# Final layer norm: order of the Vector, Scalar and output-DMA work over the five output pieces

A Trainium2 kernel in raw Bass, reviewed for correctness before it was run.

## The reference

~~~python
import numpy as np
import jax
import jax.numpy as jnp
def _softmax(x, axis=-1):
    return jax.nn.softmax(x, axis=axis)
def _gelu(x):
    return jax.nn.gelu(x, approximate=True)
def _silu(x):
    return jax.nn.silu(x)
def _sigmoid(x):
    return jax.nn.sigmoid(x)
def _layernorm(x, axis=-1, eps=1e-05):
    m = jnp.mean(x, axis=axis, keepdims=True)
    v = jnp.var(x, axis=axis, keepdims=True)
    return (x - m) / jnp.sqrt(v + eps)
def _scatter_add(tgt, idx, src, axis=0):
    return tgt.at[idx].add(src)
def _segment_sum(src, seg, n):
    return jax.ops.segment_sum(src, seg, n)
kernel_name = 'mk_seq_postln_d1_jaxref_r8_0838ae'
def setup_inputs(seed: int=0):
    np.random.seed(seed)
    _w = jnp.asarray
    def _L0_attn_setup():
        import jax, jax.numpy as jnp
        import numpy as np
        MAX_LR = 0.01
        NS_A, NS_B, NS_C = (3.4445, -4.775, 2.0315)
        def newtonschulz5(G, steps=5, eps=1e-07):
            transpose = G.shape[-2] > G.shape[-1]
            X = jnp.swapaxes(G, -2, -1) if transpose else G
            X = X / (jnp.linalg.norm(X, axis=(-2, -1), keepdims=True) + eps)
            for _ in range(steps):
                A = X @ jnp.swapaxes(X, -2, -1)
                Bm = NS_B * A + NS_C * (A @ A)
                X = NS_A * X + Bm @ X
            return jnp.swapaxes(X, -2, -1) if transpose else X
        def _reference_tuple_inner(tokens, wq, wk, wv, wo, w_lr, w_target, w_gates, rms_w):
            N = tokens.shape[1]
            scale = wq.shape[-1] ** (-0.5)
            eps = jnp.finfo(tokens.dtype).eps
            t = tokens * jax.lax.rsqrt(jnp.mean(tokens * tokens, -1, keepdims=True) + eps) * rms_w
            gates = jnp.swapaxes(jax.nn.sigmoid(t @ w_gates), -2, -1)[..., None]
            q = jnp.einsum('bnd,hde->bhne', t, wq)
            k = jnp.einsum('bnd,hde->bhne', t, wk)
            v = jnp.einsum('bnd,hde->bhne', t, wv)
            score = jnp.einsum('bhie,bhje->bhij', q, k) * scale
            causal_mask = jnp.triu(jnp.ones((N, N), bool), 1)
            score = jnp.where(causal_mask, -jnp.finfo(score.dtype).max, score)
            attn = jax.nn.softmax(score, axis=-1)
            out = jnp.einsum('bhij,bhje->bhie', attn, v) * gates
            pred_values = jnp.einsum('bhne,hed->bnd', out, wo)
            tv = t[:, 1:] @ w_target
            tv = (tv - tv.mean(-1, keepdims=True)) * jax.lax.rsqrt(tv.var(-1, keepdims=True) + 1e-05)
            ts = t[:, :-1]
            pv = pred_values[:, :-1]
            o = out[:, :, :-1]
            g = gates[:, :, :-1]
            a = attn[:, :, :-1, :-1]
            qs, ks_, vs = (q[:, :, :-1], k[:, :, :-1], v[:, :, :-1])
            lrs = jax.nn.sigmoid(ts @ w_lr) * MAX_LR
            lr, mlr = (lrs[..., 0], lrs[..., 1])
            error = tv - pv
            dout = jnp.einsum('bnd,hed->bhne', error, wo)
            du = dout * g
            delta = jnp.sum(dout * o, -1, keepdims=True)
            dv = jnp.einsum('bhij,bhie->bhje', a, du)
            dattn = jnp.einsum('bhje,bhie->bhij', vs, du)
            dscore = scale * a * (dattn - delta)
            dq = jnp.einsum('bhje,bhij->bhie', ks_, dscore)
            dk = jnp.einsum('bhie,bhij->bhje', qs, dscore)
            t_qk = ts * lr[..., None]
            t_v = ts * mlr[..., None]
            o_wo = o * mlr[:, None, :, None]
            dwq = jnp.einsum('bhie,bid->bhde', dq, t_qk)
            dwk = jnp.einsum('bhje,bjd->bhde', dk, t_qk)
            dwv = jnp.einsum('bhje,bjd->bhde', dv, t_v)
            dwo = jnp.einsum('bnd,bhne->bhed', error, o_wo)
            dwv = newtonschulz5(dwv)
            dwo = newtonschulz5(dwo)
            return (pred_values, dwq, dwk, dwv, dwo)
        key = jax.random.key(seed)
        ks = jax.random.split(key, 9)
        B, N, D, H, DH = (4, 128, 128, 8, 64)
        s = D ** (-0.5)
        return {'tokens': jax.random.normal(ks[0], (B, N, D), jnp.float32), 'wq': jax.random.normal(ks[1], (H, D, DH), jnp.float32) * s, 'wk': jax.random.normal(ks[2], (H, D, DH), jnp.float32) * s, 'wv': jax.random.normal(ks[3], (H, D, DH), jnp.float32) * s, 'wo': jax.random.normal(ks[4], (H, DH, D), jnp.float32) * s, 'w_lr': jax.random.normal(ks[5], (D, 2), jnp.float32) * 0.02, 'w_target': jax.random.normal(ks[6], (D, D), jnp.float32) * 0.02, 'w_gates': jax.random.normal(ks[7], (D, H), jnp.float32) * 0.02, 'rms_w': jnp.ones((D,), jnp.float32)}
    _L0_attn_in = _L0_attn_setup()
    def _L0_ffn_setup():
        import jax, jax.numpy as jnp
        import numpy as np
        B, T, D = (2, 128, 128)
        E = 16
        H = 256
        K = 2
        HS = H * 2
        key = jax.random.key(seed)
        ks = jax.random.split(key, 16)
        s = 0.02
        f32 = jnp.float32
        return {'x': jax.random.normal(ks[0], (B, T, D), f32), 'Wg': jax.random.normal(ks[1], (D, E), f32) * s, 'W1': jax.random.normal(ks[2], (E, D, H), f32) * s, 'b1': jax.random.normal(ks[3], (E, H), f32) * s, 'W11': jax.random.normal(ks[4], (E, D, H), f32) * s, 'b11': jax.random.normal(ks[5], (E, H), f32) * s, 'W2': jax.random.normal(ks[6], (E, H, D), f32) * s, 'b2': jax.random.normal(ks[7], (E, D), f32) * s, 'Ws1': jax.random.normal(ks[8], (D, HS), f32) * s, 'bs1': jax.random.normal(ks[9], (HS,), f32) * s, 'Ws11': jax.random.normal(ks[10], (D, HS), f32) * s, 'bs11': jax.random.normal(ks[11], (HS,), f32) * s, 'Ws2': jax.random.normal(ks[12], (HS, D), f32) * s, 'bs2': jax.random.normal(ks[13], (D,), f32) * s}
    _L0_ffn_in = _L0_ffn_setup()
    _d = {'L0_attn_tokens': _L0_attn_in['tokens'], 'L0_attn_wq': _L0_attn_in['wq'], 'L0_attn_wk': _L0_attn_in['wk'], 'L0_attn_wv': _L0_attn_in['wv'], 'L0_attn_wo': _L0_attn_in['wo'], 'L0_attn_w_lr': _L0_attn_in['w_lr'], 'L0_attn_w_target': _L0_attn_in['w_target'], 'L0_attn_w_gates': _L0_attn_in['w_gates'], 'L0_attn_rms_w': _L0_attn_in['rms_w'], 'L0_ffn_Wg': _L0_ffn_in['Wg'], 'L0_ffn_W1': _L0_ffn_in['W1'], 'L0_ffn_b1': _L0_ffn_in['b1'], 'L0_ffn_W11': _L0_ffn_in['W11'], 'L0_ffn_b11': _L0_ffn_in['b11'], 'L0_ffn_W2': _L0_ffn_in['W2'], 'L0_ffn_b2': _L0_ffn_in['b2'], 'L0_ffn_Ws1': _L0_ffn_in['Ws1'], 'L0_ffn_bs1': _L0_ffn_in['bs1'], 'L0_ffn_Ws11': _L0_ffn_in['Ws11'], 'L0_ffn_bs11': _L0_ffn_in['bs11'], 'L0_ffn_Ws2': _L0_ffn_in['Ws2'], 'L0_ffn_bs2': _L0_ffn_in['bs2']}
    _x0 = _d['L0_attn_tokens']
    _d['L0_attn_tokens'] = jax.random.normal(jax.random.fold_in(jax.random.key(seed), 1), (1, 2048, 128), dtype=_x0.dtype)
    del _x0
    return _d
def reference(L0_attn_tokens, L0_attn_wq, L0_attn_wk, L0_attn_wv, L0_attn_wo, L0_attn_w_lr, L0_attn_w_target, L0_attn_w_gates, L0_attn_rms_w, L0_ffn_Wg, L0_ffn_W1, L0_ffn_b1, L0_ffn_W11, L0_ffn_b11, L0_ffn_W2, L0_ffn_b2, L0_ffn_Ws1, L0_ffn_bs1, L0_ffn_Ws11, L0_ffn_bs11, L0_ffn_Ws2, L0_ffn_bs2):
    def _L0_attn_ref(tokens, wq, wk, wv, wo, w_lr, w_target, w_gates, rms_w):
        import jax, jax.numpy as jnp
        import numpy as np
        MAX_LR = 0.01
        NS_A, NS_B, NS_C = (3.4445, -4.775, 2.0315)
        def newtonschulz5(G, steps=5, eps=1e-07):
            transpose = G.shape[-2] > G.shape[-1]
            X = jnp.swapaxes(G, -2, -1) if transpose else G
            X = X / (jnp.linalg.norm(X, axis=(-2, -1), keepdims=True) + eps)
            for _ in range(steps):
                A = X @ jnp.swapaxes(X, -2, -1)
                Bm = NS_B * A + NS_C * (A @ A)
                X = NS_A * X + Bm @ X
            return jnp.swapaxes(X, -2, -1) if transpose else X
        def _reference_tuple_inner(tokens, wq, wk, wv, wo, w_lr, w_target, w_gates, rms_w):
            N = tokens.shape[1]
            scale = wq.shape[-1] ** (-0.5)
            eps = jnp.finfo(tokens.dtype).eps
            t = tokens * jax.lax.rsqrt(jnp.mean(tokens * tokens, -1, keepdims=True) + eps) * rms_w
            gates = jnp.swapaxes(jax.nn.sigmoid(t @ w_gates), -2, -1)[..., None]
            q = jnp.einsum('bnd,hde->bhne', t, wq)
            k = jnp.einsum('bnd,hde->bhne', t, wk)
            v = jnp.einsum('bnd,hde->bhne', t, wv)
            score = jnp.einsum('bhie,bhje->bhij', q, k) * scale
            causal_mask = jnp.triu(jnp.ones((N, N), bool), 1)
            score = jnp.where(causal_mask, -jnp.finfo(score.dtype).max, score)
            attn = jax.nn.softmax(score, axis=-1)
            out = jnp.einsum('bhij,bhje->bhie', attn, v) * gates
            pred_values = jnp.einsum('bhne,hed->bnd', out, wo)
            tv = t[:, 1:] @ w_target
            tv = (tv - tv.mean(-1, keepdims=True)) * jax.lax.rsqrt(tv.var(-1, keepdims=True) + 1e-05)
            ts = t[:, :-1]
            pv = pred_values[:, :-1]
            o = out[:, :, :-1]
            g = gates[:, :, :-1]
            a = attn[:, :, :-1, :-1]
            qs, ks_, vs = (q[:, :, :-1], k[:, :, :-1], v[:, :, :-1])
            lrs = jax.nn.sigmoid(ts @ w_lr) * MAX_LR
            lr, mlr = (lrs[..., 0], lrs[..., 1])
            error = tv - pv
            dout = jnp.einsum('bnd,hed->bhne', error, wo)
            du = dout * g
            delta = jnp.sum(dout * o, -1, keepdims=True)
            dv = jnp.einsum('bhij,bhie->bhje', a, du)
            dattn = jnp.einsum('bhje,bhie->bhij', vs, du)
            dscore = scale * a * (dattn - delta)
            dq = jnp.einsum('bhje,bhij->bhie', ks_, dscore)
            dk = jnp.einsum('bhie,bhij->bhje', qs, dscore)
            t_qk = ts * lr[..., None]
            t_v = ts * mlr[..., None]
            o_wo = o * mlr[:, None, :, None]
            dwq = jnp.einsum('bhie,bid->bhde', dq, t_qk)
            dwk = jnp.einsum('bhje,bjd->bhde', dk, t_qk)
            dwv = jnp.einsum('bhje,bjd->bhde', dv, t_v)
            dwo = jnp.einsum('bnd,bhne->bhed', error, o_wo)
            dwv = newtonschulz5(dwv)
            dwo = newtonschulz5(dwo)
            return (pred_values, dwq, dwk, dwv, dwo)
        return _reference_tuple_inner(tokens, wq, wk, wv, wo, w_lr, w_target, w_gates, rms_w)[0]
    def _L0_ffn_ref(x, Wg, W1, b1, W11, b11, W2, b2, Ws1, bs1, Ws11, bs11, Ws2, bs2):
        import jax, jax.numpy as jnp
        import numpy as np
        B, T, D = (2, 128, 128)
        E = 16
        H = 256
        K = 2
        HS = H * 2
        b, t, d = x.shape
        xf = x.reshape(b * t, d)
        n = xf.shape[0]
        logits = xf @ Wg
        _, topi = jax.lax.top_k(logits, K)
        mask = jnp.zeros((n, E), bool).at[jnp.arange(n)[:, None], topi].set(True)
        gates = jax.nn.softmax(jnp.where(mask, logits, -jnp.inf), axis=-1)
        y = jnp.zeros_like(xf)
        for e in range(E):
            h = jax.nn.silu(xf @ W1[e] + b1[e]) * (xf @ W11[e] + b11[e])
            y = y + (h @ W2[e] + b2[e]) * gates[:, e, None]
        z = jax.nn.silu(xf @ Ws1 + bs1) * (xf @ Ws11 + bs11) @ Ws2 + bs2
        return (y + z).reshape(b, t, d)
    x = L0_attn_tokens
    x = _layernorm(x + _L0_attn_ref(x, L0_attn_wq, L0_attn_wk, L0_attn_wv, L0_attn_wo, L0_attn_w_lr, L0_attn_w_target, L0_attn_w_gates, L0_attn_rms_w), axis=-1)
    x = _layernorm(x + _L0_ffn_ref(x, L0_ffn_Wg, L0_ffn_W1, L0_ffn_b1, L0_ffn_W11, L0_ffn_b11, L0_ffn_W2, L0_ffn_b2, L0_ffn_Ws1, L0_ffn_bs1, L0_ffn_Ws11, L0_ffn_bs11, L0_ffn_Ws2, L0_ffn_bs2), axis=-1)
    return x
_drawn_inputs = setup_inputs
def setup_inputs(seed=0):
    import zlib
    import numpy as np
    out = dict(_drawn_inputs(seed))
    spreads = {'L0_attn_rms_w': (1.0, 0.2)}
    factors = {'L0_attn_w_gates': 3.623,
     'L0_ffn_Wg': 3.939,
     'L0_ffn_W1': 8.0,
     'L0_ffn_b1': 8.0,
     'L0_ffn_W11': 8.0,
     'L0_ffn_b11': 8.0,
     'L0_ffn_W2': 8.0,
     'L0_ffn_b2': 16.855,
     'L0_ffn_Ws1': 4.847,
     'L0_ffn_bs1': 8.0,
     'L0_ffn_Ws11': 4.813,
     'L0_ffn_bs11': 8.0,
     'L0_ffn_Ws2': 4.802,
     'L0_ffn_bs2': 11.93}
    for name, (base, spread) in spreads.items():
        noise = np.random.default_rng([zlib.crc32(name.encode()), seed]).standard_normal(out[name].shape)
        drawn = base * np.exp(spread * noise) if base else spread * noise
        out[name] = jnp.asarray(drawn.astype(out[name].dtype))
    for name, factor in factors.items():
        out[name] = (out[name] * factor).astype(out[name].dtype)
    return out
~~~

## The kernel before

This version passed the check below.

Parts that the change does not touch are left out, as marked.

~~~python
import concourse.bass as bass
from concourse import mybir
from contextlib import ExitStack
def attention_moe_layer(nc, tokens, wq, wk, wv, wo, w_gates, rms_w, Wg, W1, b1, W11, b11, W2, b2,
                        Ws1, bs1, Ws11, bs11, Ws2, bs2, out):
    f32, f32r, bf16 = mybir.dt.float32, mybir.dt.float32r, mybir.dt.bfloat16
    i32, u32 = mybir.dt.int32, mybir.dt.uint32
    ALU, ACT, X = mybir.AluOpType, mybir.ActivationFunctionType, mybir.AxisListType.X
    P = 128
    N, D = tokens.shape[1], tokens.shape[2]
    HEADS, DH = wq.shape[0], wq.shape[2]
    E, H = W1.shape[0], W1.shape[2]
    HS = Ws1.shape[1]
    NT = N // P
    PAIRS = HEADS // 2
    BANK = 512
    BT = BANK // P
    NC = N // BANK
    TOPK = 2
    UP = 2 * H
    HB = H // P
    SB = HS // P
    SLOT_TILES = TOPK * N // P + E
    SLOTS = SLOT_TILES - 1
    REGION = N // P
    SORTED = (E + 1) * N
    HALF = NT // 2
    XB = 6
    WB = 3
    YB = 4
    IDS = 8
    UPB = UP + UP // P
    WALL = UPB + HB * D
    GT8 = P // E
    RMS_EPS = 2.0 ** -23
    LN_EPS = 1e-5
    SCALE = DH ** -0.5
    MASKED = -1e30
    ORDER = list(range(0, NT, 2)) + list(reversed(range(1, NT, 2)))
    chunks = [[(c, min(BANK, (t + 1) * P - c * BANK)) for c in range(t // BT + 1)] for t in ORDER]
    GROUPS = 2 * sum(len(c) for c in chunks)
    PROJECTIONS = 3 * NC
    FILLS = GROUPS + PROJECTIONS
    KQ_FILLS = PROJECTIONS - NC
    FREED = FILLS - NC
    RING = 4
    K, Q, V = range(3)
# ... lines 48 to 56 left out
    NORM_ORDER = sorted(range(NC), key=lambda c: max(s for s in range(NT) if ORDER[s] // BT == c))
    summed = [max(s for s in range(NT) if ORDER[s] // BT == c) + 1 for c in range(NC)]
    n0, n1, n2, n3 = NORM_ORDER
    PIECES = ((0, 2), (2, 6), (6, 10), (10, 14), (14, 16))
    LAST = len(PIECES) - 1
    WARM = 6
    WARM_END = 3
    SETS = (range(n0 * BT, (n0 + 1) * BT), range(n1 * BT, (n1 + 1) * BT), range(n3 * BT, (n2 + 1) * BT))
    assert [len(t) for t in SETS] == [BT, BT, HALF] and n2 == n3 + 1 and n0 == n1 + 1
    ROUTE_FILLS = 3
    EARLY_TILES = 1
    PACED_FROM = (0, SB + 2, 2 * SB + BT)
# ... lines 69 to 72 left out
    PLACE = {"scores": -0.15, "turn": 1.0, "times_v": 0.77, "times_wo": 0.6, "project": 0.0, "scale": 1.0}
    ACT_LAG = {"scores": 0.1, "turn": -0.3, "times_v": -0.15, "project": -0.3}
    DVE_LAG = {"turn": -0.2, "times_v": -0.4, "times_wo": 0.2}
    def pair_units(last, lag, scaled=False):
        placed = []
        for s in range(NT + 3):
# ... lines 79 to 91 left out
            for k, units in enumerate(stages):
                for i, x in enumerate(units):
                    place = s + (i + PLACE.get(x[0], 0.5)) / len(units) + lag.get(x[0], 0.0)
                    if x[0] == "scale" and x[4] == 1:
                        place -= 0.2
                    placed.append((place, s, k, i, x))
# ... lines 98 to 100 left out
    def ending(units, tail):
        cut = units.index(unit("scores", NT - 1, 1, 0, 2 * P)) + 1
        assert set(units[cut:]) <= set(tail) and not set(tail) & set(units[:cut])
        return units[:cut] + tail
    def ahead(units, after, x):
# ... lines 106 to 111 left out
    START = [("project", w, 0, c, 0) for w, c in ((K, 0), (Q, 0), (K, 1), (Q, 1), (V, 0), (K, 2), (Q, 2), (V, 1),
# ... lines 113 to 119 left out
    PE_UNITS = [pair_units(False, {}),
# ... lines 121 to 123 left out
    ACT_UNITS = [pair_units(False, ACT_LAG),
# ... lines 125 to 127 left out
    DVE_UNITS = [pair_units(False, DVE_LAG, True),
# ... lines 129 to 135 left out
    ROWS = len(long_rows)
# ... lines 137 to 140 left out
    start_fill_of = numbered(START, ("project",))
    high_of = {x: n for n, x in enumerate(x for x in PE_UNITS[0] if x[0] == "project" and x[1] != V)}
    start_high_of = {x: n for n, x in enumerate(x for x in START if x[1] != V)}
    def started(*unit):
        return unit, start_fill_of[unit], start_fill_of[unit]
    assert len(fill_of) == FILLS and FILLS % RING == 0 and PROJECTIONS % RING == 0
    assert all(x[:2] == ("project", V) for x, n in fill_of.items() if n >= FREED)
    ctx = ExitStack()
    with ctx:
        def sb(name, shape, dt, stack=ctx):
            return stack.enter_context(nc.sbuf_tensor(name, shape, dt))
        def sem(name):
            return ctx.enter_context(nc.semaphore(name))
# ... lines 154 to 183 left out
        tri_b = sb("tri_b", [P, P], bf16)
        bn = sb("bn", [P, NT, 6], f32)
        mv = sb("mv", [P, NT, 2], f32)
        rstd = sb("rstd", [P, 2, NT], f32)
        shift = sb("shift", [P, NT], f32)
# ... lines 189 to 257 left out
        x_sorted = nc.dram_tensor("x_sorted", (SORTED, D + 2), f32, kind="Internal").ap()
        y_rows = nc.dram_tensor("y_rows", (TOPK * N + SORTED, D), f32, kind="Internal").ap()
        def bank(name):
            return ctx.enter_context(nc.psum_tensor(name, [P, BANK], f32))
# ... lines 262 to 270 left out
        def sum_bank(t):
            a, b = PIECES[LAST]
            if t >= a:
                return (ps_t[0], ps_t[1])[2 * (t - a) // (b - a)], (t - a) % ((b - a) // 2)
            i = max(i for i in range(LAST) if PIECES[i][0] <= t)
            return ps_s[i], t - PIECES[i][0]
        def sum_of(t):
            bank, n = sum_bank(t)
            return bank[:, n * D:(n + 1) * D]
# ... lines 280 to 325 left out
        ONE = 1
# ... lines 327 to 329 left out
        def _(sp):
# ... lines 331 to 365 left out
            sp.dma_start(ws_up[:, 1, :], Ws11).then_inc(shw_in, 16)
            sp.dma_start(ws_down[:, :, :], Ws2.rearrange("(m p) d -> p m d", p=P)).then_inc(shw_in, 16)
            sp.wait_ge(zero_set, 2)
            view = x_sorted.rearrange("(g n p) d -> g p n d", p=P, n=BT)
            numbers = x_sorted.rearrange("(r n p) d -> r p n d", p=P, n=REGION)
            def empty_groups(groups):
                for g in groups:
                    sp.dma_start(view[g, :, :, 0:D + 1], zeros[:, :].rearrange("p (n d) -> p n d", d=D + 1)).then_inc(zfill, 16)
            empty_groups(range(groups // 2))
            for p in range(PAIRS - 1):
                for x in PE_UNITS[0]:
                    if x[:2] == ("project", K):
                        k_across(x, p * KQ_FILLS + (KQ_FILLS + high_of[x]),
                                 p * FREED + (KQ_FILLS + fill_of[x] + ONE), k_twice)
                if p == 0:
                    empty_groups(range(groups // 2, groups))
                if p == 1:
                    with nc.allow_non_contiguous_dma("one number of each row, 136 KB"):
                        for r in range(E + 1):
                            sp.dma_start(numbers[r, :, :, D + 1].bitcast(i32),
                                         empty_row[:, r * REGION:(r + 1) * REGION]).then_inc(zfill, 16)
            sp.wait_ge(freed, ONE + KQ_FILLS + (PAIRS - 1) * FREED + GROUPS + ROUTE_FILLS)
            sp.dma_start(w_all[:, :, 0:H], W1.rearrange("e d h -> d e h")).then_inc(moe_in, 16)
            sp.dma_start(w_all[:, :, H:UP], W11.rearrange("e d h -> d e h")).then_inc(moe_in, 16)
            for m in range(HB):
                sp.dma_start(w_all[:, :, UPB + m * D:UPB + (m + 1) * D],
                             W2[:, m * P:(m + 1) * P, :].rearrange("e p d -> p e d")).then_inc(moe_in, 16)
            regs = [[sp.alloc_register(f"first_row{k}{i}") for i in range(IDS)] for k in range(2)]
            first_rows = [[], []]
            def load_rows(r):
                sp.load(regs[r % 2], row_i[0:1, r * IDS:(r + 1) * IDS])
                first_rows[r % 2][:] = [sp.snap(reg, min_val=0, max_val=SORTED - P) for reg in regs[r % 2]]
            sp.wait_ge(table_ready, 1)
            load_rows(0)
            sp.wait_ge(scattered, 16 * TOPK * NT)
            for n in range(SLOTS):
                if n % IDS == 1 and n // IDS + 1 < SLOT_TILES // IDS:
                    load_rows(n // IDS + 1)
                if n >= XB:
                    sp.wait_ge(xgT_psum, n - XB + 1)
                    sp.wait_ge(row_noted, n - XB + 1)
                at = first_rows[n // IDS % 2][n % IDS]
                sp.dma_start(xg[:, n % XB, :], x_sorted[bass.ds(at, P), :]).then_inc(xg_in[n % XB], 16)
            for b in range(YB):
                sp.wait_ge(y_out[b], 16 * len(range(b, SLOTS, YB)))
            pairs = y_rows[0:TOPK * N, :].rearrange("(p n k) d -> p n (k d)", p=P, k=TOPK)
            results = out[0].rearrange("(n p) d -> p n d", p=P)
            for i, (a, b) in enumerate(PIECES):
                sp.dma_start(yg[:, a:b, :, :].rearrange("p n k d -> p n (k d)"), pairs[:, a:b, :]).then_inc(yg_in[i], 16)
            for i in (*range(LAST - 1), LAST, LAST - 1):
                a, b = PIECES[i]
                if i == LAST:
                    sp.wait_ge(fin_last, 1)
                else:
                    sp.wait_ge(fin_ready, i + 1)
                sp.dma_start(results[:, a:b, :], x_acc[:, a:b, :]).then_inc(out_done, 16)
            sp.wait_ge(out_done, 16 * len(PIECES))
        @block.gpsimd
        def _(pool):
            nc.gpsimd.memset(ident[:, :], 0.0).then_inc(pool_step, 1)
            nc.gpsimd.memset(mask[:, :], 0.0).then_inc(pool_step, 1)
            nc.gpsimd.memset(tri_b[:, :], 1.0).then_inc(pool_step, 1)
            pool.wait_ge(pool_step, 3)
            nc.gpsimd.affine_select(out=ident[:, :], in_=ident[:, :], compare_op=ALU.not_equal, fill=1.0,
                                    base=0, pattern=[[-1, P]], channel_multiplier=1).then_inc(ident_set, 1)
            def last_tile(i):
                pool.wait_ge(rms_ready, i + 1)
                t = (i + 1) * BT - 1
                nc.gpsimd.tensor_scalar(xn[:, t, :], x_acc[:, t, :], stat[:, 2, t:t + 1], None, ALU.mult).then_inc(xn_rest, 1)
            last_tile(0)
            nc.gpsimd.affine_select(out=mask[:, BANK - P:BANK], in_=mask[:, BANK - P:BANK], compare_op=ALU.is_ge,
                                    fill=MASKED, base=0, pattern=[[-1, P]], channel_multiplier=1).then_inc(consts, 1)
            last_tile(1)
            last_tile(2)
            nc.gpsimd.affine_select(out=tri_b[:, :], in_=tri_b[:, :], compare_op=ALU.is_gt, fill=0.0,
                                    base=0, pattern=[[1, P]], channel_multiplier=-1).then_inc(consts, 1)
            last_tile(3)
            nc.gpsimd.memset(ones_b[:, :], 1.0).then_inc(consts, 1)
            nc.gpsimd.memset(b2_pad[:, :, :], 0.0).then_inc(b2_set, 1)
            nc.gpsimd.memset(bs2_pad[:, :, :], 0.0).then_inc(b2_set, 1)
            nc.gpsimd.memset(zeros[:, :], 0.0).then_inc(zero_set, 1)
            nc.gpsimd.iota(empty_row[:, :], pattern=[[P, SORTED // P]], base=TOPK * N,
                           channel_multiplier=1).then_inc(zero_set, 1)
            pool.wait_ge(w_in, 32)
            pool.wait_ge(wo_in, 32)
            def project_weights(p):
                for n, w in enumerate((wk_sb, wq_sb)):
                    nc.gpsimd.tensor_copy(wkq_p[:, n, :].rearrange("d (a e) -> d a e", a=2),
                                          w[:, bass.ds(p * 2, 2), :]).then_inc(pair_w, 1)
            def out_weights(p):
                nc.gpsimd.tensor_copy(wo_p[:, :], wo_sb[:, bass.ds(p, 1), :]
                                      .rearrange("d a e -> d (a e)")).then_inc(pair_wo, 1)
            out_weights(0)
            nc.gpsimd.iota(ie[:, :, :], pattern=[[0, NT], [1, E]], base=0, channel_multiplier=0,
                           allow_small_or_imprecise_dtypes=True).then_inc(route_consts, 1)
            nc.gpsimd.iota(it[:, :, :], pattern=[[1, SLOT_TILES], [0, E]], base=0, channel_multiplier=0,
                           allow_small_or_imprecise_dtypes=True).then_inc(route_consts, 1)
            nc.gpsimd.iota(it1[:, :], pattern=[[1, SLOT_TILES]], base=0, channel_multiplier=0,
                           allow_small_or_imprecise_dtypes=True).then_inc(route_consts, 1)
# ... lines 465 to 479 left out
            def gated_sums(p):
                if p == 0:
                    pool.wait_ge(halves_set, 2)
                for s in range(NT):
                    if p == PAIRS - 1 and s == summed[n0] + 2:
                        row_scale(0)
                    if p == PAIRS - 1 and s == summed[n0] + 4:
                        pool.wait_ge(x1_ready, BT)
                        nc.gpsimd.tensor_copy(rows1_n0[:, :, 0:D], rows0[:, n0 * BT:(n0 + 1) * BT, 0:D]).then_inc(rows_early, 1)
# ... lines 489 to 556 left out
        def _(act):
            def project(unit, n, fills, p):
# ... lines 559 to 565 left out
                else:
                    for h in range(2):
                        rows = slice(h * DH, (h + 1) * DH)
                        ins = nc.scalar.activation((k_h, q_hl)[w][h][rows, c * BANK:(c + 1) * BANK],
                                                   ps_s[n % RING][rows, :], ACT.Copy)
                    ins.then_inc(high, 1)
            for w, src in ((K, wk), (Q, wq)):
                act.dma_start(wkq_p[:, w, :].rearrange("d (a e) -> d a e", a=2),
# ... lines 574 to 580 left out
            def first_tiles(i):
                act.wait_ge(rms_ready, i + 1)
                for t in range(i * BT, (i + 1) * BT - 1):
                    ins = nc.scalar.activation(xn[:, t, :], x_acc[:, t, :], ACT.Copy, scale=stat[:, 2, t:t + 1])
                ins.then_inc(xn_ready, 1)
            root(0)
            first_tiles(0)
# ... lines 588 to 608 left out
            def pair(p, units, fill_of):
# ... lines 610 to 632 left out
                for x in units:
                    stage, s, h, c, w = x
                    if stage == "project":
                        project(x, fill_of[x], p * FILLS + (PROJECTIONS + fill_of[x]), p)
                    elif stage == "scores" and (c, w) == chunks[s][-1]:
                        exps(s, h, fill_of[x])
                    elif stage == "turn":
                        move(s, h, c, w)
                    elif stage == "times_v" and (c, w) == pv_groups(s)[-1]:
                        unload(s)
                    elif stage == "turn_x":
# ... lines 644 to 674 left out
                    gate_difference(1)
                    x_across(n2)
                if n == 3:
                    rows_twice(n2)
                if n == 4:
                    x_across(n3)
                if n == 5:
                    rows_twice(n3)
                if n == 6:
                    gates_across(1)
                    gate_difference(2)
                if n == 13:
                    gates_across(2)
            def x_turned(n):
                act.wait_ge(xgT_psum, n + 1)
                nc.scalar.activation(xgT[:, n % 2, :], ps_t[n % 2][:, 0:P], ACT.Copy).then_inc(xgT_ready, 1)
            def y_out_of_psum(n):
                if n >= YB:
                    act.wait_ge(y_out[n % YB], 16 * (n // YB))
                act.wait_ge(row_noted, n + 1)
                act.wait_ge(down_e, n + 1)
                nc.scalar.activation(y_sb[:, n % YB, :], ps_o[n % 2][:, 0:D], ACT.Copy,
                                     scale=row_all[:, n, 0:1].bitcast(f32)).then_inc(y_ready, 1)
            x_turned(0)
            x_turned(1)
            for n in range(SLOTS):
                b = n % 2
                act.wait_ge(w_ready, n + 1)
                act.wait_ge(up_e, n * 2 + 1)
                for m in range(HB):
                    cols = slice(m * P, (m + 1) * P)
                    nc.scalar.activation(sil[:, b, cols], ps_s[2 * b][:, cols], ACT.Silu,
                                         bias=w_now[:, n % WB, UP + m:UP + m + 1]).then_inc(sil_e, 1)
                if n + 2 < SLOTS:
                    x_turned(n + 2)
                if n >= 1:
                    y_out_of_psum(n - 1)
            y_out_of_psum(SLOTS - 1)
            act.preload_act_table(ACT.Sqrt)
            def roots(i):
                a, b = PIECES[i]
                act.wait_ge(fin_var, i + 1)
                nc.scalar.activation(rstd[:, 0, a:b], rstd[:, 1, a:b], ACT.Sqrt).then_inc(fin_std, 1)
            def normed(i):
                act.wait_ge(fin_shift, i + 1)
                for t in range(*PIECES[i]):
                    ins = nc.scalar.activation(x_acc[:, t, :], sum_of(t), ACT.Identity,
                                               bias=shift[:, t:t + 1], scale=rstd[:, 1, t:t + 1])
                ins.then_inc(fin_ready, 1)
            roots(0)
            normed(0)
            roots(1)
            for i in range(2, LAST + 1):
                roots(i)
                normed(i - 1)
        @block.vector
        def _(dve):
            steps = [0]
            def link(ins):
                steps[0] += 1
                ins.then_inc(dve_step, 1)
                dve.wait_ge(dve_step, steps[0])
            def project(unit, n, highs):
                _, w, _, c, _ = unit
                if w != V:
                    dve.wait_ge(high, highs + 1)
                    cols = slice(c * BANK, (c + 1) * BANK)
                    for h in range(2):
                        rows = slice(h * DH, (h + 1) * DH)
                        free = slice((1 - h) * DH, (2 - h) * DH)
                        low = (k_l[h][rows, cols], q_hl[h][free, cols])[w]
                        ins = nc.vector.tensor_tensor(low, ps_s[n % RING][rows, :],
                                                      (k_h, q_hl)[w][h][rows, cols].bitcast(f32), ALU.subtract)
                    ins.then_inc(freed, 1)
            def squares(i):
                dve.wait_ge(x_in[i], 16)
                for t in range(i * BT, (i + 1) * BT):
                    ins = nc.vector.tensor_tensor_reduce(out=xn[:, t, :], in0=x_acc[:, t, :], in1=x_acc[:, t, :],
                                                         scale=1.0 / D, scalar=RMS_EPS, op0=ALU.mult, op1=ALU.add,
                                                         accum_out=stat[:, 0, t:t + 1])
                ins.then_inc(ms_ready, 1)
            def inverse(i):
                cols = slice(i * BT, (i + 1) * BT)
                dve.wait_ge(std_ready, i + 1)
                nc.vector.reciprocal(stat[:, 2, cols], stat[:, 1, cols]).then_inc(rms_ready, 1)
            def weighted(c):
                if c == 0:
                    dve.wait_ge(gw_in, 32)
                dve.wait_ge(xnT_ready, c + 1)
                nc.vector.tensor_scalar(tT[:, c * BANK:(c + 1) * BANK], ps_t[c % 2][:, :], rmsw[:, 0:1], None,
                                        ALU.mult).then_inc(tT_ready, 1)
            def lows(c):
                for w in (K, Q):
                    x = ("project", w, 0, c, 0)
                    project(x, start_fill_of[x], start_high_of[x])
            squares(0)
            inverse(0)
            squares(1)
            squares(2)
            inverse(1)
            inverse(2)
            weighted(0)
            squares(3)
            inverse(3)
# ... lines 779 to 788 left out
            dve.wait_ge(consts, 3)
            def statistics(src, tiles):
                for t in tiles:
                    ins = nc.vector.bn_stats(bn[:, t, :], src(t))
                link(ins)
                for t in tiles:
                    ins = nc.vector.bn_aggr(mv[:, t, :], bn[:, t, :])
                link(ins)
            def norm(stage, c):
                i, tiles, cols = NORM_ORDER.index(c), range(c * BT, (c + 1) * BT), slice(c * BT, (c + 1) * BT)
                if stage == "stats":
                    if c in (n0, n3):
                        done = summed[c]
                        dve.wait_ge(acc_done, (PAIRS - 1) * NT + (ONE + done))
                        nc.vector.bn_stats(bn[:, ORDER[done - 1], :], x_acc[:, ORDER[done - 1], :]).then_inc(seen, 1)
                    dve.wait_ge(seen, summed[c])
                    for t in tiles:
                        ins = nc.vector.bn_aggr(mv[:, t, :], bn[:, t, :])
                    link(ins)
                    nc.vector.tensor_scalar(rstd[:, 1, cols], mv[:, cols, 1], LN_EPS, None, ALU.add).then_inc(var_ready, 1)
                else:
                    dve.wait_ge(ln_rstd, i + 1)
                    for t in tiles:
                        nc.vector.tensor_scalar(rows0[:, t, 0:D], x_acc[:, t, :], mv[:, t, 0:1], rstd[:, 0, t:t + 1],
                                                ALU.subtract, ALU.mult).then_inc(x1_ready, 1)
            def in_set(i):
                return slice(SETS[i][0], SETS[i][-1] + 1)
            def largest_logits(i):
                cols = in_set(i)
                for t in SETS[i]:
                    ins = nc.vector.max(top8[:, t, :], logits[:, t, :])
                link(ins)
                nc.vector.tensor_tensor(gat[:, 0, cols], top8[:, cols, 1], top8[:, cols, 0],
                                        ALU.subtract).then_inc(gate_diff, 1)
# ... lines 823 to 827 left out
            def choose(i):
                cols, tiles = in_set(i), len(SETS[i])
                for t in SETS[i]:
                    ins = nc.vector.max_index(idx8[:, t, :], top8[:, t, :], logits[:, t, :])
                link(ins)
                for k in range(TOPK):
                    ins = nc.vector.tensor_copy(idxf[:, k, cols], idx8[:, cols, k])
                link(ins)
                link(nc.vector.tensor_tensor(hot[:, :, cols, :],
                                             ie[:, cols, :].unsqueeze(1).to_broadcast([P, TOPK, tiles, E]),
# ... lines 838 to 873 left out
            def gates(sets):
                for i in sets:
                    cols = in_set(i)
                    dve.wait_ge(gates_ready, TOPK * (i + 1))
                    for k in range(TOPK):
                        ins = nc.vector.tensor_tensor(gated[:, k, cols], hot[:, k, cols],
                                                      rows(k, cols)[:, :, D].unsqueeze(2).to_broadcast([P, len(SETS[i]), E]),
                                                      ALU.mult)
                link(ins)
                cols = slice(min(SETS[i][0] for i in sets), max(SETS[i][-1] for i in sets) + 1)
                nc.vector.tensor_tensor(gated[:, 0, cols], gated[:, 0, cols], gated[:, 1, cols],
                                        ALU.add).then_inc(gated_ready, 1)
            def pair(p, units, fill_of):
                def scores(s, h, c, w, n):
                    if c == 0 and s >= 2:
                        dve.wait_ge(turned, p * GROUPS + (ONE + group_end(s - 2, h)))
                    dve.wait_ge(fill, p * FILLS + (PROJECTIONS + n + 1))
# ... lines 891 to 897 left out
                    else:
                        nc.vector.tensor_scalar(
                            probs[s % 2][h][:, c * BANK:c * BANK + w], ps_s[n % RING][:, 0:w], -SCALE, None,
                            ALU.mult, ALU.min, accum_out=least).then_inc(freed, 1)
                    if c == len(chunks[s]) - 1 and (s, h) in long_rows:
                        dve.wait_ge(freed, p * FREED + (KQ_FILLS + n + 1 + ONE))
                        nc.vector.tensor_reduce(nmax[:, row], cmin[:, h, 0:c + 1], X, ALU.min).then_inc(row_max, 1)
# ... lines 905 to 929 left out
                def add(s):
                    t = ORDER[s]
                    dve.wait_ge(wo_done, p * NT + (ONE + s + 1))
                    nc.vector.tensor_tensor(x_acc[:, t, :], ps_o[s % 2][:, P:P + D], x_acc[:, t, :],
                                            ALU.add).then_inc(acc_done, 1)
                    if p == PAIRS - 1 and s >= 1 and s != summed[n0]:
                        dve.wait_ge(acc_done, p * NT + (ONE + s))
                        nc.vector.bn_stats(bn[:, ORDER[s - 1], :], x_acc[:, ORDER[s - 1], :]).then_inc(seen, 1)
                for x in units:
                    stage, s, h, c, w = x
# ... lines 940 to 964 left out
            def shared_act(n):
                m = n % SB
                dve.wait_ge(sil_done, n + 1)
                if n // SB >= 2 and m == 0:
                    dve.wait_ge(down_s, n // SB - 1)
                nc.vector.scalar_tensor_tensor(out=act_s[:, n // SB % 2, m, :], in0=up_bank(n, 1)[:, :],
# ... lines 971 to 1026 left out
                elif n == 8:
                    shared_add(0)
                elif n == 9:
                    tiles_of_experts()
                elif n == 10:
                    gates((2,))
                    experts_of_slots()
                elif n == 11:
                    rows_of_slots()
                elif n == 12:
                    shared_add(1)
            dve.wait_ge(moe_in, 16 * (2 + HB))
            regs = [[dve.alloc_register(f"expert_up{k}{i}") for i in range(IDS)] for k in range(2)]
            experts = [[], []]
            def load_experts(r):
                dve.load(regs[r % 2], exp_i[0:1, r * IDS:(r + 1) * IDS])
                experts[r % 2][:] = [dve.snap(reg, min_val=0, max_val=E - 1) for reg in regs[r % 2]]
            def weights_of(n):
                if n >= WB:
                    dve.wait_ge(down_e, n - WB + 1)
                e = experts[n // IDS % 2][n % IDS]
                nc.vector.tensor_copy(w_now[:, n % WB, :], w_all[:, bass.ds(e, 1), :]
                                      .rearrange("p a n -> p (a n)")).then_inc(w_ready, 1)
            dve.wait_ge(expert_ready, 1)
            load_experts(0)
            weights_of(0)
            weights_of(1)
            shared_add(NC - 2)
            shared_add(NC - 1)
            for n in range(SLOTS):
                b = n % 2
                if 1 <= n < SLOTS - 1:
                    weights_of(n + 1)
                dve.wait_ge(up_e, n * 2 + 2)
                if n >= 2:
                    dve.wait_ge(down_e, n - 1)
                for m in range(HB):
                    dve.wait_ge(sil_e, n * HB + (m + 1))
                    cols = slice(m * P, (m + 1) * P)
                    ins = nc.vector.scalar_tensor_tensor(
                        out=hid[:, b, cols], in0=ps_s[2 * b + 1][:, cols],
                        scalar=w_now[:, n % WB, UP + HB + m:UP + HB + m + 1], in1=sil[:, b, cols],
                        op0=ALU.add, op1=ALU.mult)
                ins.then_inc(hid_e, 1)
                if n % IDS == IDS // 2 and n // IDS + 1 < SLOT_TILES // IDS:
                    load_experts(n // IDS + 1)
            def variances(i):
                a, b = PIECES[i]
                dve.wait_ge(summed_up, i + 1)
                statistics(sum_of, range(a, b))
                nc.vector.tensor_scalar(rstd[:, 1, a:b], mv[:, a:b, 1], LN_EPS, None, ALU.add).then_inc(fin_var, 1)
            def shifts(i):
                a, b = PIECES[i]
                dve.wait_ge(fin_std, i + 1)
                link(nc.vector.reciprocal(rstd[:, 1, a:b], rstd[:, 0, a:b]))
                if i < LAST:
                    nc.vector.scalar_tensor_tensor(out=shift[:, a:b], in0=mv[:, a:b, 0], scalar=-1.0,
                                                   in1=rstd[:, 1, a:b], op0=ALU.mult, op1=ALU.mult).then_inc(fin_shift, 1)
            variances(0)
            shifts(0)
            variances(1)
            for i in range(2, LAST + 1):
                variances(i)
                shifts(i - 1)
            shifts(LAST)
            for t in range(*PIECES[LAST]):
                ins = nc.vector.tensor_scalar(x_acc[:, t, :], sum_of(t), mv[:, t, 0:1], rstd[:, 1, t:t + 1],
                                              ALU.subtract, ALU.mult)
            ins.then_inc(fin_last, 1)
        @block.tensor
        def _(pe):
            def turn(dst, src):
                return nc.tensor.transpose(dst, src, ident[:, :])
            def project(unit, n, q):
                _, w, _, c, _ = unit
                if w == V:
                    for j in range(BT):
                        t = c * BT + j
                        mm = nc.tensor.matmul(ps_s[n % RING][:, j * P:(j + 1) * P], tT[:, t * P:(t + 1) * P],
                                              wv_sb[:, bass.ds(q * P, P)], start=True, stop=True)
                else:
                    mm = nc.tensor.matmul(ps_s[n % RING][:, :], wkq_p[:, w, :],
                                          tT[:, c * BANK:(c + 1) * BANK], start=True, stop=True)
                mm.then_inc(fill, 1)
            def bank_left(x):
                if x[1] == V:
                    pe.wait_ge(v_ready, x[3] + 1)
                else:
                    pe.wait_ge(freed, ONE + start_high_of[x] + 1)
            def project_start(w, c):
                x = ("project", w, 0, c, 0)
                n = start_fill_of[x]
                if n >= RING:
                    bank_left(START[n - RING])
                project(x, n, 0)
            def turn_xn(i):
                pe.wait_ge(xn_ready, i + 1)
                pe.wait_ge(xn_rest, i + 1)
                if i >= 2:
                    pe.wait_ge(tT_ready, i - 1)
                for j in range(BT):
                    mm = turn(ps_t[i % 2][:, j * P:(j + 1) * P], xn[:, i * BT + j, :])
                mm.then_inc(xnT_ready, 1)
            def gate_logits(c):
                for t in range(c * BT, (c + 1) * BT):
                    mm = nc.tensor.matmul(ps_o[0][:, t * HEADS:(t + 1) * HEADS], tT[:, t * P:(t + 1) * P],
                                          wgate_sb[:, :], start=True, stop=True)
                if c == NC - 1:
                    mm.then_inc(z_ready, 1)
            pe.wait_ge(pool_step, 2)
            for _ in range(WARM):
                nc.tensor.matmul(ps_s[RING - 1][:, 0:2 * P], mask[:, 0:P], mask[:, 0:2 * P], start=True, stop=True)
            pe.wait_ge(ident_set, 1)
# ... lines 1140 to 1168 left out
            def pair(p, units, fill_of):
                def free_bank(n):
                    if n < RING and p == 0:
                        bank_left(START[len(START) - RING + n])
                    elif n < RING:
# ... lines 1174 to 1176 left out
                def scores(s, h, c, w, n):
                    t = ORDER[s]
                    if p == 0 and h == 0 and c == t // BT and t % BT == 0:
                        pe.wait_ge(freed, ONE + start_high_of["project", Q, 0, c, 0] + 1)
                        pe.wait_ge(k_first[c], 64)
                    if p > 0 and s == 0 and h == 0:
                        pe.wait_ge(freed, p * FREED + (ONE + KQ_FILLS))
                        pe.wait_ge(k_twice, p * (64 * NC))
# ... lines 1185 to 1276 left out
            def shared_down(i):
# ... lines 1278 to 1283 left out
                for j in range(BT):
# ... lines 1285 to 1290 left out
                    mm = nc.tensor.matmul(ps_t[i % 2][:, j * P:(j + 1) * P], gatedT[:, t // GT8, :],
                                          b2_pad[:, t % GT8, :], start=False, stop=True)
                    if i == 0 and j == 1:
                        places(2)
                mm.then_inc(down_s, 1)
# ... lines 1296 to 1323 left out
            for n in range(2, NC * SB):
# ... lines 1325 to 1337 left out
                if n == 13:
                    gates_across(2)
                if n % SB == SB - 1 and n >= SB:
                    shared_down(n // SB - 1)
            shared_down(NC - 1)
# ... lines 1343 to 1374 left out
            def add_up(i, src, first, last):
                a, b = PIECES[i]
                half = a + (b - a) // 2
                for u, v in ((a, half), (half, b)) if i == LAST else ((a, b),):
                    bank, n = sum_bank(u)
                    mm = nc.tensor.matmul(bank[:, n * D:(n + v - u) * D], ident[:, :], src[:, u:v, :], start=first, stop=last)
# ... lines 1381 to 1390 left out
_INS = ['L0_attn_tokens', 'L0_attn_wq', 'L0_attn_wk', 'L0_attn_wv', 'L0_attn_wo', 'L0_attn_w_gates', 'L0_attn_rms_w',
        'L0_ffn_Wg', 'L0_ffn_W1', 'L0_ffn_b1', 'L0_ffn_W11', 'L0_ffn_b11', 'L0_ffn_W2', 'L0_ffn_b2',
        'L0_ffn_Ws1', 'L0_ffn_bs1', 'L0_ffn_Ws11', 'L0_ffn_bs11', 'L0_ffn_Ws2', 'L0_ffn_bs2']
def kernel(**inputs):
# ... lines 1395 to 1400 left out
    for name in _INS:
# ... lines 1402 to 1404 left out
        aps[short] = nc.dram_tensor(f"in_{name}", a.shape, _mybir.dt.from_np(a.dtype), kind="ExternalInput").ap()
    aps["out"] = nc.dram_tensor("out_0", (1, 2048, 128), _mybir.dt.float32, kind="ExternalOutput").ap()
# ... lines 1407 to 1410 left out
~~~

## The change

The tail of the kernel normalises the sixteen token tiles in five pieces, with statistics on the Vector engine, square roots and most of the scaling on the Scalar engine, and stores on the sync queue. The change lets the shift of piece `i - 1` be computed two tiles into the statistics of piece `i`, so that the Scalar engine can begin scaling a piece earlier. The Scalar engine then runs `roots(i)` and `normed(i)` as a plain sequence. The stores go out in piece order, with the last piece last.

~~~diff
--- before.py
+++ after.py
@@ -411,9 +411,9 @@
             pairs = y_rows[0:TOPK * N, :].rearrange("(p n k) d -> p n (k d)", p=P, k=TOPK)
             results = out[0].rearrange("(n p) d -> p n d", p=P)
             for i, (a, b) in enumerate(PIECES):
                 sp.dma_start(yg[:, a:b, :, :].rearrange("p n k d -> p n (k d)"), pairs[:, a:b, :]).then_inc(yg_in[i], 16)
-            for i in (*range(LAST - 1), LAST, LAST - 1):
+            for i in range(LAST + 1):
                 a, b = PIECES[i]
                 if i == LAST:
                     sp.wait_ge(fin_last, 1)
                 else:
@@ -720,14 +720,12 @@
                 for t in range(*PIECES[i]):
                     ins = nc.scalar.activation(x_acc[:, t, :], sum_of(t), ACT.Identity,
                                                bias=shift[:, t:t + 1], scale=rstd[:, 1, t:t + 1])
                 ins.then_inc(fin_ready, 1)
-            roots(0)
-            normed(0)
-            roots(1)
-            for i in range(2, LAST + 1):
+            for i in range(LAST):
                 roots(i)
-                normed(i - 1)
+                normed(i)
+            roots(LAST)
         @block.vector
         def _(dve):
             steps = [0]
             def link(ins):
@@ -1072,9 +1070,16 @@
                     load_experts(n // IDS + 1)
             def variances(i):
                 a, b = PIECES[i]
                 dve.wait_ge(summed_up, i + 1)
-                statistics(sum_of, range(a, b))
+                for t in range(a, b):
+                    ins = nc.vector.bn_stats(bn[:, t, :], sum_of(t))
+                    if i > 1 and t == a + 1:
+                        shifts(i - 1)
+                link(ins)
+                for t in range(a, b):
+                    ins = nc.vector.bn_aggr(mv[:, t, :], bn[:, t, :])
+                link(ins)
                 nc.vector.tensor_scalar(rstd[:, 1, a:b], mv[:, a:b, 1], LN_EPS, None, ALU.add).then_inc(fin_var, 1)
             def shifts(i):
                 a, b = PIECES[i]
                 dve.wait_ge(fin_std, i + 1)
@@ -1086,9 +1091,8 @@
             shifts(0)
             variances(1)
             for i in range(2, LAST + 1):
                 variances(i)
-                shifts(i - 1)
             shifts(LAST)
             for t in range(*PIECES[LAST]):
                 ins = nc.vector.tensor_scalar(x_acc[:, t, :], sum_of(t), mv[:, t, 0:1], rstd[:, 1, t:t + 1],
                                               ALU.subtract, ALU.mult)
~~~

## The check

The check is the build for the chip, then a run in the instruction-level simulator with its race detector on. The run must end, and the outputs must be finite and agree with the reference within bounds. The ways it can end:

A. it passes
B. a data race: two accesses to the same memory (SBUF, PSUM or DRAM) that nothing orders, a PSUM bank conflict among them
C. a semaphore race: a wait that different increments can meet, or an increment or clear that is not ordered with a wait and can change what the wait sees
D. deadlock or hang: instructions wait on each other for ever, whether the build finds the cycle, the simulator stops, or the run times out
E. NaN or inf turns up in an output or on the way
F. wrong values: finite, but they differ from the reference by more than the check allows
G. a read of memory that was never written or still holds another tile's data, or an access out of bounds
H. the build refuses the kernel: no space, an operand or instruction that the hardware rules do not allow, or a check of the builder such as low-precision accumulation
I. the chip stops the program with an error

## The review, before the run

**Engine order, checked for a cycle.** ACT now runs roots 0, normed 0, up to roots 3, normed 3, then roots 4.
- `roots(i)` needs `fin_var` at i+1. `normed(i)` needs `fin_shift` at i+1.
- DVE `variances(i)` for i = 2..4 calls `shifts(i - 1)`, which needs `fin_std` at i. That comes from `roots(i-1)`, which precedes `normed(i-1)` on ACT.
- `normed(3)` needs `fin_shift` 4, given inside `variances(4)`. `roots(4)` needs `fin_var` 5, given at its end.
- There is no cycle. Counts are five `fin_var`, five `fin_std`, four `fin_shift`, four `fin_ready` and one `fin_last`.

**Stores.** The loop waits for `fin_ready` 1 to 4 and then `fin_last`. `out_done` still reaches 16 * 5. Safe.

**PSUM banks.** Pieces 0 to 3 use `ps_s[0..3]`, and tiles 14 and 15 use `ps_t[0]` and `ps_t[1]`. `normed(i-1)` now overlaps the rest of `variances(i)`, but the two read different banks. PE finished bank i before `summed_up` i+1. Safe.

**`rstd`, `mv`, `shift` across engines.** ACT reads `rstd[:, 1, a:b]` before `fin_std`, and the reciprocal overwrites it after. Pieces are disjoint columns. `mv` of piece i-1 was linked in the previous call. Safe.

**`dve_step`, the least trusted place.** `link(ins)` adds one to `steps`, attaches an increment to `ins`, and waits for the new total. It works only if `ins` is the newest instruction carrying a `dve_step` increment. `variances` now emits `shifts(i - 1)`, with a `link` of its own, between the `bn_stats` and their `link(ins)`.

Let S be the total on entry.
- Pieces 2 and 3 have four tiles. `shifts` runs after the second `bn_stats`, and two more follow. The final `ins` is tile a+3, issued after the reciprocal. The reciprocal takes the semaphore to S+1 and its wait asks for S+1. `bn_stats(a+3)` takes it to S+2 and its wait asks for S+2. Correct.
- Piece 4 is (14, 16). `t == a + 1` is tile 15, the last one. The emitted order is `bn_stats(14)`, `bn_stats(15)`, wait `fin_std` 4, reciprocal into `rstd[:, 1, 10:14]`, wait `dve_step` S+1, `scalar_tensor_tensor` into `shift[:, 10:14]`, wait S+2.
- After that, `link(ins)` attaches an increment to `bn_stats(15)`, which stands before the reciprocal in the stream. At run time `bn_stats(15)` raises the semaphore to S+1 and the reciprocal raises it to S+2. The wait for S+1 guarding the `scalar_tensor_tensor` is therefore met by `bn_stats(15)`.

That instruction reads `in1=rstd[:, 1, a:b]`, which the reciprocal just before it writes, and nothing now orders the two. The Trainium skill's VectorE page says that queue order and the drain do not make a same-engine read after write safe. The kernel agrees: it waits on its own semaphores elsewhere, as in `dve.wait_ge(freed, ...)` before the `tensor_reduce` over `cmin`. The race detector should report the pair on `rstd`, columns 10 to 14.

The later wait for S+2 covers both increments, so `bn_aggr` of tiles 14 and 15 is ordered. `shifts(LAST)` links properly.

**Could it be reported as a semaphore race?** Both increments come from one in-order engine, so S+1 always belongs to `bn_stats(15)`. The wait is deterministic but names the wrong producer. A data race is the likelier report.

**Numerics.** The arithmetic is the same as before. If the simulator executes in order, the values would be right. Shapes and initialisation are unchanged.

**Build.** `shifts` is defined before the first call of `variances`. Attaching an increment to an earlier instruction object should be accepted.

Chances: A 7%, B 77%, C 9%, D 1%, E 1%, F 2%, G 1%, H 1%, I 1%.

Forecast: B.

## The result

The version failed with a data race.

~~~text
RaceCondition: Single-core race (core 0)
READ(rstd) without proper synchronization with prior op WRITE(rstd) which is DVE instruction #1296, but this READ is only synchronized with DVE instructions through #1295.
Prior Instruction I-6153 : DVE Reciprocal wait:S[fin_std]>=4 out=[dt.float32@rstd_set+26:[[32, 128], [1, 4]]] in=[dt.float32@rstd_set+10:[[32, 128], [1, 4]]]  update:S[dve_step]++1
Current Instruction I-6155 : DVE TensorScalarPtr wait:S[dve_step]>=64 out=[dt.float32@shift_set+10:[[16, 128], [1, 4]]] in=[dt.float32@mv_set+20:[[32, 128], [2, 4]], -1, dt.float32@rstd_set+26:[[32, 128], [1, 4]]] op0=AluOpType.mult reverse0=False op1=AluOpType.mult reverse1=False apply_transpose=False is_tensor_scalar_addr=False is_scalar_tensor_tensor=True is_tensor_tensor_scan=False negate_second_output=False  update:S[fin_shift]++1
~~~

## The repair

A later version passed the same check. Against the failing version:

~~~diff
--- before.py
+++ after.py
@@ -1066,21 +1066,21 @@
                         scalar=w_now[:, n % WB, UP + HB + m:UP + HB + m + 1], in1=sil[:, b, cols],
                         op0=ALU.add, op1=ALU.mult)
                 ins.then_inc(hid_e, 1)
                 if n % IDS == IDS // 2 and n // IDS + 1 < SLOT_TILES // IDS:
                     load_experts(n // IDS + 1)
             def variances(i):
                 a, b = PIECES[i]
                 dve.wait_ge(summed_up, i + 1)
                 for t in range(a, b):
+                    if i > 1 and t == a + (b - a) // 2:
+                        shifts(i - 1)
                     ins = nc.vector.bn_stats(bn[:, t, :], sum_of(t))
-                    if i > 1 and t == a + 1:
-                        shifts(i - 1)
                 link(ins)
                 for t in range(a, b):
                     ins = nc.vector.bn_aggr(mv[:, t, :], bn[:, t, :])
                 link(ins)
                 nc.vector.tensor_scalar(rstd[:, 1, a:b], mv[:, a:b, 1], LN_EPS, None, ALU.add).then_inc(fin_var, 1)
             def shifts(i):
                 a, b = PIECES[i]
                 dve.wait_ge(fin_std, i + 1)
                 link(nc.vector.reciprocal(rstd[:, 1, a:b], rstd[:, 0, a:b]))
~~~

## Why

**What the tool names.** The write is a DVE Reciprocal that waits for `fin_std` at 4 and writes `rstd_set+26`, four elements wide. `rstd` is `[P, 2, NT]` with `NT` = 16, so offset 26 is `rstd[:, 1, 10]`, and the four elements are columns 10 to 13. That is `PIECES[3]`, so the instruction belongs to `shifts(3)`. The read is the `scalar_tensor_tensor` of the same call: it writes `shift` from column 10 and takes `rstd_set+26` as its second tensor. The change calls `shifts(3)` from inside `variances(4)`.

**The cause.** `link(ins)` assumes that `ins` is the newest instruction that raises `dve_step`. It adds one to `steps`, puts an increment on `ins`, and waits for the new total. In the failing version the loop has these lines:

`ins = nc.vector.bn_stats(bn[:, t, :], sum_of(t))`
`if i > 1 and t == a + 1:`
`    shifts(i - 1)`

After the loop comes `link(ins)`. `shifts` makes a `link` of its own, so Python allots its count first. The increment on `ins` is added later, to whichever instruction `ins` names.

**The arithmetic.** The reading instruction waits for `dve_step` >= 64, so the total on entry was 63.
- Pieces 2 and 3 have four tiles. `shifts` stands after the second `bn_stats`, and `ins` ends as the fourth, which comes after the reciprocal. The counts agree with stream order.
- Piece 4 is `(14, 16)`, where `t == a + 1` is tile 15, the last. The stream is `bn_stats` of 14, `bn_stats` of 15, reciprocal, wait for 64, `scalar_tensor_tensor`, wait for 65.
- `ins` is still `bn_stats` of 15, which precedes the reciprocal. It raises `dve_step` to 64, and the reciprocal raises it to 65.

The wait for 64, meant for the reciprocal, is therefore met by the instruction before it. This matches the message: the write is instruction #1296, and the read is synchronized only through #1295. The tool does not name #1295; the code order makes it `bn_stats` of tile 15.

**The repair.** It moves the call to `shifts(i - 1)` above the `bn_stats` line inside the loop. Whatever tile is chosen, a `bn_stats` now follows the reciprocal, and `ins` names an instruction after it. In piece 4 the order becomes `bn_stats` of 14, reciprocal (64), wait for 64, `scalar_tensor_tensor`, `bn_stats` of 15 (65). The wait for 64 can be met only by the reciprocal. This cures the ordering; it does not merely quiet the detector.

The new condition `t == a + (b - a) // 2` only sets the position. In the four-tile pieces it gives `t == a + 2` before that tile, which is the same stream as before. In piece 4 it gives tile 15 again, now ahead of its `bn_stats`. Moving the call while keeping `t == a + 1` would also give correct counts (not run).

The reordered `roots` and `normed` calls and the store order are the same in the failing and the passing version, so the repair did not need to touch them.

**Not settled.** The values of the failing run are not shown, so it is unknown whether the simulated numbers were wrong.

## On a chip

Harm on a chip is plausible but not shown for this pair. The Trainium skill's page "VectorE: DVE Perf Modes" reports consecutive Vector instructions with no semaphore between them reading stale results on trn2, and here the wait can be met by `bn_stats` of tile 15 alone, whether or not the reciprocal has finished. A stale read would give `shift` columns 10 to 13 computed from the variance plus epsilon that `rstd[:, 1]` held before, and so wrong outputs for those four tiles.

## The review in hindsight

The review was right in both letter and cause. The deciding step was to follow `ins` separately for each piece length, without stopping at the four-tile pieces where the counts work. It noted that piece 4 is `(14, 16)` so that "`t == a + 1` is tile 15, the last one", and then that the later `link(ins)` puts its increment on an instruction "which stands before the reciprocal in the stream". From that it named the pair, the tensor and the columns that the tool reported: its "columns 10 to 14" is the slice `10:14`, whose last column is 13. Its S is 63 by the tool's message.

It also separated this from a semaphore race correctly: both increments come from one in-order engine, so the wait is always met by the same, wrong, instruction. No real flaw stands out.

## What to carry to other kernels

When a helper both counts increments in emission order and attaches them to an instruction object made earlier, check that nothing else calls the helper between making that instruction and passing it in. If something does, a wait can be met by an older instruction than the one it is meant for, even with a correct final total. Work such a change through for the shortest trip of the loop: here the four-tile pieces were sound and only piece 4, with two tiles, failed. Do not rely on queue order on the Vector engine to cover a read that directly follows its write.
